# A change to a kernel

A Trainium2 kernel in raw Bass. Each change is traced through the code before it is run; then its result is given, and at the end why.

## The inputs

From the reference program:

~~~python
kernel_name = 'mk_cond_seq_d4_seqx_r4_9128f4'
~~~

The reference program's inputs, by name, type and shape:

~~~text
x: float32 [64, 64, 256]
cond_1024: float32 [64, 256]
fside_BxSx3_0: float32 [64, 64, 3]
L0_cond_W_mod: float32 [256, 1536]
L0_cond_b_mod: float32 [1536]
L0_cond_W_qkv: float32 [256, 3072]
L0_cond_W_out: float32 [1024, 256]
L0_cond_b_out: float32 [256]
L0_cond_W1: float32 [256, 1024]
L0_cond_b1: float32 [1024]
L0_cond_W2: float32 [1024, 256]
L0_cond_b2: float32 [256]
L1_cond_norm1_w: float32 [256]
L1_cond_qkv_w: float32 [768, 256]
L1_cond_q_norm_w: float32 [16]
L1_cond_k_norm_w: float32 [16]
L1_cond_proj_w: float32 [256, 256]
L1_cond_proj_b: float32 [256]
L1_cond_norm2_w: float32 [256]
L1_cond_w1: float32 [682, 256]
L1_cond_w3: float32 [682, 256]
L1_cond_w2: float32 [256, 682]
L1_cond_ada_w: float32 [1536, 256]
L1_cond_ada_b: float32 [1536]
L2_cond_in_proj_w: float32 [768, 256]
L2_cond_in_proj_b: float32 [768]
L2_cond_out_w: float32 [256, 256]
L2_cond_out_b: float32 [256]
L2_cond_mlp_w1: float32 [1024, 256]
L2_cond_mlp_b1: float32 [1024]
L2_cond_mlp_w2: float32 [256, 1024]
L2_cond_mlp_b2: float32 [256]
L2_cond_film_w: float32 [1536, 256]
L2_cond_film_b: float32 [1536]
L2_cond_tg_fc_w: float32 [1024, 256]
L2_cond_tg_fc_b: float32 [1024]
L2_cond_tg_out_w: float32 [256, 512]
L2_cond_tg_out_b: float32 [256]
L3_cond_ln_g: float32 [256]
L3_cond_ln_b: float32 [256]
L3_cond_W1: float32 [256, 256]
L3_cond_b1: float32 [256]
L3_cond_W2: float32 [256, 8192]
L3_cond_b2: float32 [8192]
~~~

## The kernel

This version passes the check below. Parts that the changes do not touch are left out, as marked.

~~~python
import numpy as np
import concourse.bass as bass
from concourse import mybir
from contextlib import ExitStack
F32 = mybir.dt.float32
F32R = mybir.dt.float32r
ACT = mybir.ActivationFunctionType
ALU = mybir.AluOpType
AXX = mybir.AxisListType.X
LN_EXP = "natural_log_exp_and_others"
P = 128
B, T, D = 64, 64, 256
N = B * T
DH = D // P
CH = 512
NCH = N // CH
CB = CH // T
TL = CH // P
NT = N // P
H = 16
PAIRS = H // 2
DH0 = 64
DH1 = 16
# ... lines 24 to 26 left out
RANK = 8
GB = P // RANK
CREDIT = 4
SH_A, SC_A, G_A, SH_M, SC_M, G_M = range(6)
class Count:
    def __init__(self, handle):
        self.h, self.base = handle, CREDIT
    def at(self, n):
        return n + self.base
    def passed(self, n):
        self.base += n
def cond_stack_kernel(nc, io):
    ctx = ExitStack()
    with ctx:
# ... lines 41 to 45 left out
        def count(name):
            c = Count(ctx.enter_context(nc.semaphore(name)))
            counts.append(c)
            return c
        X = sb("X", [P, DH, N])
        MOD = [sb(f"MOD{l}", [P, 6, DH, B]) for l in range(3)]
# ... lines 52 to 55 left out
        hmask4 = sb("hmask4", [P, 4])
        rope_c1 = sb("rope_c1", [P, NT, 12])
        rope_s1 = sb("rope_s1", [P, NT, 12])
        bias_cols = sb("bias_cols", [P, 34])
        BC = {"b_out0": 0, "b2_0": 2, "b_out1": 4, "b_out2": 6, "b2_2": 8, "b_tgo": 10, "b1_0": 12, "b1_2": 20, "zero": 28}
        tgb = sb("tgb", [P, 8])
        spare = sb("spare", [P, 2])
        BK = [pb(f"bank{i}", [P, 512]) for i in range(4)]
        S2 = pb("S2", [P, 2, 512])
        O2 = pb("O2", [P, 2, 512])
        f_xs, f_xh, f_xl, f_mean, f_d, f_dd, f_ss, f_sqh, f_sql, f_var, f_v, f_ln, f_rs = [
# ... lines 67 to 69 left out
        out_ready, out_taken, x_added = count("out_ready"), count("out_taken"), count("x_added")
        w_in, w_hi, w_lo, w_lp, w_lv = count("w_in"), count("w_hi"), count("w_lo"), count("w_lp"), count("w_lv")
        wt_in = [count(f"wt_in{i}") for i in range(3)]
        d_in = count("d_in")
        out_st = [count("out_st0"), count("out_st1")]
        q_ps, k_ps, v_ps = count("q_ps"), count("k_ps"), count("v_ps")
        q_sb, ka_sb, kd_sb, va_sb, vd_sb = [count(n) for n in ("q_sb", "ka_sb", "kd_sb", "va_sb", "vd_sb")]
        pj_free = [count("pj_free0"), count("pj_free1")]
        s_ready, s_max, s_sub, p_exp, p_sum, p_rec = [count(n) for n in ("s_ready", "s_max", "s_sub", "p_exp", "p_sum", "p_rec")]
        pt_ps, pt_sb, o_ps, o_sb, ot_ps, ot_hi, ot_lo = [
# ... lines 80 to 87 stand in the diff
        step_v, step_a, step_p = count("step_v"), count("step_a"), count("step_p")
        out_dma = count("out_dma")
        spare_done = count("spare_done")
        x_in = [count(f"x_in{i}") for i in range(3)]
        c_set, c_sil, c_ang, c_sin, wv_in = count("c_set"), count("c_sil"), count("c_ang"), count("c_sin"), count("wv_in")
# ... lines 93 to 97 left out
        with nc.Block() as block:
            @block.sync
            def _(sp):
# ... lines 101 to 111 left out
        def tok(c):
            return bass.ds(c * CH, CH)
        def place(name, shape, off, dt=F32):
            return nc.alloc_sbuf_tensor_at(name, shape, dt, offset=S0 + off)
# ... lines 116 to 118 left out
            def take(self, name, shape, dt=F32):
                size = 4
                for n in shape[1:]:
                    size *= n
                t = place(name, shape, self.off, dt)
                self.off += -(-size // 32) * 32
                assert self.off <= self.end, (name, self.off, self.end)
                return t
        class Weights:
# ... lines 128 to 143 left out
            def high(self, act, n):
                for i in range(self.n_hi, min(self.n_hi + n, len(self.pieces))):
                    g, first, hi, _, raw = self.pieces[i]
# ... lines 147 to 150 left out
            def low(self, eng, n):
                v = eng is nc.vector
                mine = [i for i in range(len(self.pieces)) if self.by_dve[i] == v]
                for i in mine[self.n_lo[v]:self.n_lo[v] + n]:
                    _, _, hi, lo, raw = self.pieces[i]
# ... lines 156 to 176 left out
        RT = place("RT", [P, DH, CH], 45056)
        R = 49152
        END = R + 116800
        class Front:
# ... lines 181 to 197 left out
            def at(self, c, n):
                return self.base[c] + n
# ... lines 200 to 245 left out
            def pool_h(self, pool, c, p):
# ... lines 247 to 254 left out
                for k in range(DH):
                    m = MOD[self.l][:, self.i_sh, k, bass.ds(c * CB, CB)].unsqueeze(2).to_broadcast([P, CB, T])
                    last = nc.gpsimd.tensor_tensor(H32[p][:, k].rearrange("p (b t) -> p b t", t=T),
# ... lines 258 to 262 left out
            def pe_mean(self, pe, c):
                if self.centred and self.whole(c):
                    self.x_ready(pe, c)
                    self.free_mean(self, pe, c)
                    for k in range(DH):
                        last = nc.tensor.matmul(self.mean_bank, mean_f[:], X[:, k, tok(c)], start=(k == 0), stop=(k == DH - 1))
                    last.then_inc(f_mean.h, 1)
                elif self.centred:
                    pe.wait_ge(f_xl.h, self.at(f_xl, c + 1))
                    self.free_mean(self, pe, c)
                    self._sum(self.mean_bank).then_inc(f_mean.h, 1)
# ... lines 274 to 277 left out
            def dve_d(self, dve, c):
                if self.centred:
                    dve.wait_ge(f_mean.h, self.at(f_mean, c + 1))
                    dve.wait_ge(f_h.h, self.at(f_h, c))
                    self.x_ready(dve, c)
                    nc.vector.tensor_tensor(Dv[:], X[:, :, tok(c)], self.mean_bank.unsqueeze(1).to_broadcast([P, DH, CH]),
                                            ALU.subtract).then_inc(f_d.h, 1)
# ... lines 285 to 313 left out
        def early(fr, nf, c, more):
            if more == 2:
                return fr, c + 2
            if nf is not None and nf.norm:
                return nf, c + 2 - NCH
            return None, None
# ... lines 320 to 332 left out
        def chunks(eng, body, unrolled=False):
            if unrolled:
                for c in range(NCH):
                    body(c, c % 2, 2 if c < NCH - 2 else NCH - 1 - c)
                return
            with eng.Fori(0, NCH // 2 - 1) as j:
                body(2 * j, 0, 2)
                body(2 * j + 1, 1, 2)
            body(NCH - 2, 0, 1)
            body(NCH - 1, 1, 0)
        def split3(out, w_hi_ap, w_lo_ap, x_hi, x_lo, first, last):
            nc.tensor.matmul(out, w_lo_ap, x_hi, start=first, stop=False)
            nc.tensor.matmul(out, w_hi_ap, x_lo, start=False, stop=False)
            return nc.tensor.matmul(out, w_hi_ap, x_hi, start=False, stop=last)
# ... lines 347 to 350 left out
        def residual_half(c, l, m, i_g, bcol, bank):
            nc.vector.scalar_tensor_tensor(
                out=RT[:, m].rearrange("p (b t) -> p b t", t=T), in0=bank[:, m].rearrange("p (b t) -> p b t", t=T),
                scalar=bias_cols[:, bcol + m:bcol + m + 1],
                in1=MOD[l][:, i_g, m, bass.ds(c * CB, CB)].unsqueeze(2).to_broadcast([P, CB, T]),
                op0=ALU.add, op1=ALU.mult).then_inc(out_taken.h, 1)
        def residual_pool(pool, c):
            pool.wait_ge(out_taken.h, out_taken.at(2 * c + 2))
            nc.gpsimd.tensor_tensor(spare[:, 0:1], RT[:, 0, 0:1], RT[:, 1, 0:1], ALU.add).then_inc(spare_done.h, 1)
            pool.wait_ge(spare_done.h, spare_done.at(1))
            nc.gpsimd.tensor_tensor(X[:, :, tok(c)], X[:, :, tok(c)], RT[:], ALU.add).then_inc(x_added.h, 1)
# ... lines 362 to 382 left out
        def attention0(st, nxt):
            if True:
                fr, nf, wt = st.front, nxt.front, nxt.weights
                WQK, WO, WV = st.WQK, st.WO, st.WV
# ... lines 387 to 393 left out
                VB = [work.take(f"VB0_{i}", [P, CB, 2, 2, DH0]) for i in range(2)]
# ... lines 395 to 522 left out
                def steps(step, residual):
                    def body(c, p, more):
                        for j in range(2, PAIRS):
                            step(c, j, p, more)
                        for j in range(2):
                            step(c + 1, j, 1 - p, more, tail=True)
                        residual(c)
                    return body
                def nxt(c, j, p):
                    return (c, j + 1, p) if j < PAIRS - 1 else (c + 1, 0, 1 - p)
                with nc.Block() as block:
# ... lines 534 to 651 left out
                    def _(act):
# ... lines 653 to 655 left out
                        for i, sign in enumerate((-1.0, 1.0)):
                            nc.scalar.activation(rope_s1[:].rearrange("p t (a i) -> p t a i", i=2)[:, :, :, i], an2[:], ACT.Sin,
                                                 scale=sign).then_inc(c_sin.h, 1)
# ... lines 659 to 672 left out
                        def step(c, j, p, more, tail=False, first=False):
# ... lines 674 to 685 left out
                            ahead = (not tail and (more or j < PAIRS - 1)) or (tail and more)
# ... lines 687 to 710 left out
                        step(0, 1, 0, 2, first=True)
                        chunks(act, steps(step, lambda c: None))
# ... lines 713 to 718 stand in the diff
                        dve.wait_ge(d_in.h, d_in.at(16 * n_small))
                        step_c(nc.vector.tensor_tensor(hmask4[:], hmask[:, 0:4], hmask[:, 4:8], ALU.add))
                        for f, w in enumerate(io["freqs"]):
                            step_c(nc.vector.tensor_scalar(ang[:, :, :, f], pos[:], w, None, ALU.mult))
# ... lines 723 to 750 left out
                        def step(c, j, p, more, tail=False, first=False):
# ... lines 752 to 770 left out
                            ahead = (not tail and (more or j < PAIRS - 1)) or (tail and more)
# ... lines 772 to 796 left out
                        def residual(c):
                            dve.wait_ge(out_ready.h, out_ready.at((c + 1) * PAIRS))
                            residual_dve(dve, c, 0, G_A, BC["b_out0"], O2)
# ... lines 800 to 808 left out
                    def _(pool):
# ... lines 810 to 820 left out
                        def body(c, p, more):
                            f, cc = early(fr, nf, c, more)
                            lf, lc, lp = late(fr, nf, c, p, more)
                            if not f.whole(cc):
                                f.pool_xs(pool, cc)
                            lf.pool_h(pool, lc, lp)
                            if not f.whole(cc):
                                f.pool_xl(pool, cc)
                            f.pool_ss(pool, cc)
                            f.pool_sql(pool, cc)
                            if not more:
                                wt.low(pool, wt.all())
                            residual_pool(pool, c)
# ... lines 834 to 856 left out
        def feed_forward(st, nxt, l, bcol_in, bcol_out, off_work, hyper=None):
            if True:
# ... lines 859 to 888 left out
                with nc.Block() as block:
# ... lines 890 to 987 left out
                    def _(dve):
# ... lines 989 to 1005 left out
                        def body(c, p, more):
# ... lines 1007 to 1041 left out
                    def _(pool):
                        def body(c, p, more):
                            f, cc = early(fr, nf, c, more)
                            lf, lc, lp = late(fr, nf, c, p, more)
                            full = f and f.centred and not f.whole(cc)
                            if full:
                                f.pool_xs(pool, cc)
                            if lf and lf.norm:
                                lf.pool_h(pool, lc, lp)
                            if more == 1 and wt:
                                wt.low(pool, 3)
                            if full:
                                f.pool_xl(pool, cc)
                            if f:
                                f.pool_ss(pool, cc)
                                f.pool_sql(pool, cc)
                            if more == 1 and wt:
                                wt.low(pool, wt.all())
                            if not more:
                                nxt.fills(pool)
                            residual_pool(pool, c)
# ... lines 1063 to 1072 left out
                if kind != "gelu":
                    g_mul.passed(n)
                out_taken.passed(2 * NCH)
        def attention12_plan(l):
            tag = f"a{l}"
            st = Stage(Front(l, SH_A, SC_A, l == 2, 1e-6, whole_mean=True), None)
# ... lines 1079 to 1097 stand in the diff
                        sp.dma_start(VBI[half * T:(half + 1) * T], io["l2_vrow"][half:half + 1].to_broadcast([T, PAIRS, DH1])).then_inc(d_in.h, 16)
                    sp.dma_start(RC[:], io["rope2"]).then_inc(d_in.h, 16)
            def fills(pool):
# ... lines 1101 to 1109 left out
        def attention12(st, nxt, l):
            if True:
                tag = f"a{l}"
                fr, nf, wt = st.front, nxt.front, nxt.weights
                WQK, WO, WV, WN, VBI, RC, VB = st.WQK, st.WO, st.WV, st.WN, st.VBI, st.RC, st.VB
# ... lines 1115 to 1120 left out
                work = Region(R, R + 43008)
                SQ = work.take("SQ" + tag, [P, 2 * H, DH1])
                SS = work.take("SS" + tag, [P, 4, 2 * H])
                QN = [work.take(f"QN{tag}{i}", [P, 2 * H, DH1]) for i in range(2)]
                RA = work.take("RA" + tag, [P, 2 * H, DH1])
                RB = work.take("RB" + tag, [P, 2 * H, DH1])
                QT = [work.take(f"QT{tag}{i}", [P, 2, P]) for i in range(2)]
                KB = [work.take(f"KB{tag}{i}", [P, 2, 2, 4, T]) for i in range(2)]
                SP = [work.take(f"SP{tag}{i}", [P, H, T]) for i in range(2)]
                PT = work.take("PT" + tag, [P, PAIRS, P])
# ... lines 1131 to 1143 stand in the diff
                    if not first:
                        pe.wait_ge(qk_n.h, qk_n.at(tt))
                    for i, (xp, wp) in enumerate(((0, 1), (1, 0), (0, 0))):
                        for k in range(DH):
                            last = nc.tensor.matmul(QKB[:], (HH, HL)[xp][p][:, k, t * P:(t + 1) * P], WQK[wp][:, k],
                                                    start=(i == 0 and k == 0), stop=(i == 2 and k == DH - 1))
                    last.then_inc(q_ps.h, 1)
                def pe_v(pe, tt, t, c, p, first):
# ... lines 1152 to 1159 left out
                    last.then_inc(v_ps.h, 1)
                def v_src(half):
                    return VBK[half * T:(half + 1) * T, 0:2 * P].rearrange("p (b r d) -> p b r d", b=2, r=PAIRS)
                def act_square(act, tt):
                    if l == 1:
                        act.wait_ge(q_ps.h, q_ps.at(tt + 1))
                        act.wait_ge(ss_sum.h, ss_sum.at(tt))
# ... lines 1167 to 1174 stand in the diff
                    act.wait_ge(v_ps.h, v_ps.at(tt + 1))
                    if l == 1:
                        if not (isinstance(tt, int) and tt < 2):
                            act.wait_ge(o_ps.h, o_ps.at(tt - 3))
                        nc.scalar.activation(VB[t][0:T, :, :, 0, 0:DH1], v_src(0), ACT.Copy).then_inc(va_sb.h, 1)
                def dve_v(dve, tt, t):
                    dve.wait_ge(v_ps.h, v_ps.at(tt + 1))
                    if not (isinstance(tt, int) and tt < 2):
                        dve.wait_ge(o_ps.h, o_ps.at(tt - 3))
                    if l == 2:
                        for half in range(2):
                            nc.vector.tensor_tensor(VB[t][half * T:(half + 1) * T, :, :, half, 0:DH1], v_src(half),
                                                    VBI[half * T:(half + 1) * T].unsqueeze(1).to_broadcast([T, 2, PAIRS, DH1]),
                                                    ALU.add).then_inc((va_sb, vd_sb)[half].h, 1)
                    else:
                        nc.vector.tensor_copy(VB[t][T:P, :, :, 1, 0:DH1], v_src(1)).then_inc(vd_sb.h, 1)
                def dve_sum(dve, tt):
# ... lines 1192 to 1206 stand in the diff
                    else:
                        dve.wait_ge(q_ps.h, q_ps.at(tt + 1))
                    if not (isinstance(tt, int) and tt < 2):
                        dve.wait_ge(t4_ps.h, t4_ps.at(tt - 1))
                    if l == 1:
                        nc.vector.tensor_tensor(QN[t % 2][:], qk, SS[:, 3].unsqueeze(2).to_broadcast([P, 2 * H, DH1]), ALU.mult).then_inc(qk_n.h, 1)
                    else:
                        nc.vector.tensor_tensor(QN[t % 2][:], qk, WN[:], ALU.add).then_inc(qk_n.h, 1)
                def pool_rope(pool, tt, t):
# ... lines 1216 to 1231 left out
                    pool.wait_ge(rc.h, rc.at(tt))
                    nc.gpsimd.tensor_tensor(RA[:, :, 0:n], q[:, :, 0:n], cs, ALU.mult).then_inc(ra.h, 1)
                    for o, a, s_ in halves:
                        nc.gpsimd.tensor_tensor(o, a, s_, ALU.mult).then_inc(rb.h, 1)
                    pool.wait_ge(ra.h, ra.at(tt + 1))
                    pool.wait_ge(rb.h, rb.at(2 * tt + 2))
# ... lines 1238 to 1250 stand in the diff
                        nxt.loads(sp)
                        wt.load_all(sp)
                        sp.wait_ge(d_in.h, d_in.at(n_d))
                    @block.tensor
                    def _(pe):
                        st.weights.ready(pe, st.weights.all())
                        pe.wait_ge(d_in.h, d_in.at(n_d))
                        def qk_t(pe, tt, t):
                            pe.wait_ge(rc.h, rc.at(tt + 1))
                            if not (isinstance(tt, int) and tt < 2):
                                pe.wait_ge(pt_sb.h, pt_sb.at(2 * tt - 3))
                            for g in range(4):
                                last = nc.tensor.transpose(TR_T4[:, g * P:(g + 1) * P], QN[t % 2][:, 8 * g:8 * g + 8].rearrange("p h d -> p (h d)"), ident[:])
                            last.then_inc(t4_ps.h, 1)
                        def weights_t(pe, tt, t, followed):
                            pe.wait_ge(p_exp.h, p_exp.at(tt + 1))
# ... lines 1267 to 1275 stand in the diff
                                last.then_inc(pt_ps.h, 1)
                        def weigh(pe, tt, t):
                            pe.wait_ge(va_sb.h, va_sb.at(tt + 1)); pe.wait_ge(vd_sb.h, vd_sb.at(tt + 1))
                            pe.wait_ge(o_sb.h, o_sb.at(tt))
                            w_ = 2 * (DH1 + 1)
                            for r in range(PAIRS):
                                if r % 4 == 0:
                                    pe.wait_ge(pt_sb.h, pt_sb.at(2 * tt + 1 + r // 4))
                                rp = pair_at(r)
                                for b in range(2):
# ... lines 1286 to 1320 stand in the diff
                                    for b in range(2):
                                        for z in range(2):
                                            rows = slice(z * 64, (z + 1) * 64)
                                            last = nc.tensor.matmul(SB_[b * T:(b + 1) * T, z, g * 4 * T:(g + 1) * 4 * T],
# ... lines 1325 to 1397 stand in the diff
                            if t == 2:
                                f.act_sqh(act, cc)
                            if t == 3 and more:
# ... lines 1401 to 1405 left out
                        for t in range(2):
                            act_square(act, t)
                            act_v(act, t, t)
                            act_root(act, t)
                        q_t(0, 0)
# ... lines 1411 to 1434 stand in the diff
                                dve.wait_ge(s_ready.h, s_ready.at(tt + 1))
                                sv = SB_[:].rearrange("p g (h k) -> p (g h) k", k=T)
                                nc.vector.tensor_reduce(mx[:, t % 2], sv, AXX, ALU.max).then_inc(s_max.h, 1)
                            if ahead(t, more, tail, 2):
                                dve_qk(dve, tt + 2, (t + 2) % TL)
                            if more or not tail:
# ... lines 1441 to 1453 stand in the diff
                                dve.wait_ge(o_ps.h, o_ps.at(tt))
                                ov = O.rearrange("p (h d) -> p h d", d=DH1 + 1)
                                nc.vector.reciprocal(rs[:], ov[:, :, DH1]).then_inc(p_rec.h, 1)
# ... lines 1457 to 1476 stand in the diff
                            dve_qk(dve, t, t)
                        spread_k(0, 0)
# ... lines 1479 to 1490 stand in the diff
                                pool_rope(pool, tt + 2, (t + 2) % TL)
# ... lines 1492 to 1497 stand in the diff
                                f.pool_sql(pool, cc)
                            if t == 3 and more:
                                f.pool_h(pool, cc, p)
# ... lines 1501 to 1517 stand in the diff
                b = Region(R + 16384, R + 32768)
                self.W2 = [a.take(f"w2_{i}", [P, 2, DH, 512]) for i in range(3)]
                self.As = a.take("As", [P, 2, DH, B, RANK])
                self.b2r = a.take("b2r", [P, D * RANK])
# ... lines 1522 to 1669 left out
        def low_rank(st):
            HB = CB // 2
            HT = HB * T
# ... lines 1673 to 1783 left out
def kernel(**a):
# ... lines 1785 to 1840 left out
    io = {k: nc.dram_tensor(k + "_dram", v.shape, F32, kind="ExternalInput").ap() for k, v in arrays.items()}
    io["out"] = nc.dram_tensor("out_dram", (D, N), F32, kind="ExternalOutput").ap()
    io["scrA"] = nc.dram_tensor("scrA_dram", (2, P, DH, B * RANK), F32, kind="Internal").ap()
    io["scrB"] = nc.dram_tensor("scrB_dram", (2, B, D * RANK), F32, kind="Internal").ap()
# ... lines 1845 to 1848 left out
~~~

## The check

Each version is built for the chip and then run in the instruction-level simulator with its race detector on. The run must end, and the outputs must be finite and agree with the reference within bounds. A version can fail by a data race, a semaphore race, a deadlock, NaN or inf, wrong values, a read of memory that it has not written, or a refusal by the build. The simulator fills memory that was never written with NaN and refuses most reads of bytes that still belong to an earlier tile.

## Change 1, to the kernel above

~~~diff
--- before.py
+++ after.py
@@ -80,8 +80,8 @@
             count(n) for n in ("pt_ps", "pt_sb", "o_ps", "o_sb", "ot_ps", "ot_hi", "ot_lo")]
         a_ps, g_act, g_hi, g_lo, g_used, g_mul, g_act2 = [
             count(n) for n in ("a_ps", "g_act", "g_hi", "g_lo", "g_used", "g_mul", "g_act2")]
-        t4_ps, sq_sb, ss_sum, ss_eps, ss_ln, ss_exp, ss_n1, ss_n2, ss_r = [
-            count(n) for n in ("t4_ps", "sq_sb", "ss_sum", "ss_eps", "ss_ln", "ss_exp", "ss_n1", "ss_n2", "ss_r")]
+        t4_ps, sq_sb, ss_sum, ss_ln, ss_exp, ss_n1, ss_n2, ss_r = [
+            count(n) for n in ("t4_ps", "sq_sb", "ss_sum", "ss_ln", "ss_exp", "ss_n1", "ss_n2", "ss_r")]
         qk_n, qk_w, ra, rb, rc, tr_free0, tr_free1 = [
             count(n) for n in ("qk_n", "qk_w", "ra", "rb", "rc", "tr_free0", "tr_free1")]
         tr_free = [tr_free0, tr_free1]
@@ -713,6 +713,7 @@
                     @block.vector
                     def _(dve):
                         step_c = seq(dve, step_v)
+                        step_c(nc.vector.memset(spare[:, 1:2], 1e-6))
                         nc.vector.memset(mean_f[:], 1.0 / D).then_inc(c_set.h, 1)
                         dve.wait_ge(c_set.h, c_set.at(1))
                         nc.vector.tensor_copy(mean_w[:], mean_f[:]).then_inc(c_set.h, 1)
@@ -1079,19 +1080,18 @@
             res = Region(R + 57344, R + 83456)
             WQK = st.WQK = [res.take(f"WQK{tag}_{i}", [P, DH, 2 * D], F32R) for i in range(2)]
             WQKf = place(f"WQK{tag}_f", [P, DH, 2 * D], res.off - DH * 2 * D * 4)
-            WO = st.WO = [res.take(f"WO{tag}_{i}", [P, DH, D], F32R) for i in range(2)]
-            WOf = place(f"WO{tag}_f", [P, DH, D], res.off - DH * D * 4)
+            WO = st.WO = res.take(f"WO{tag}", [P, DH, D])
             WV = st.WV = res.take("WV" + tag, [P, DH, 2, P])
             WN = st.WN = res.take("WN" + tag, [P, 2 * H, DH1])
             VBI = st.VBI = res.take("VBI" + tag, [P, PAIRS, DH1])
             RC = st.RC = res.take("RC" + tag, [P, 2, DH1])
             VB = st.VB = [res.take(f"VB{tag}{i}", [P, 2, PAIRS, 2, DH1 + 1]) for i in range(TL)]
             w = io[f"l{l}_wqk"]
-            groups = [[(w[k * P:(k + 1) * P, :], WQK[0][:, k], WQK[1][:, k], WQKf[:, k]) for k in range(DH)]
-                      + [(io[f"l{l}_wo"].rearrange("(k p) n -> p k n", p=P), WO[0][:], WO[1][:], WOf[:])]]
+            groups = [[(w[k * P:(k + 1) * P, :], WQK[0][:, k], WQK[1][:, k], WQKf[:, k]) for k in range(DH)]]
             st.weights = Weights(groups)
             def loads(sp):
                 sp.dma_start(WV[:], io[f"l{l}_wv"].rearrange("(k p) (a n) -> p k a n", p=P, a=2)).then_inc(d_in.h, 16)
+                sp.dma_start(WO[:], io[f"l{l}_wo"].rearrange("(k p) n -> p k n", p=P)).then_inc(d_in.h, 16)
                 sp.dma_start(WN[:], io[f"l{l}_qkrow"].rearrange("(o h) d -> o h d", o=1).to_broadcast([P, 2 * H, DH1])).then_inc(d_in.h, 16)
                 if l == 2:
                     for half in range(2):
@@ -1131,13 +1131,14 @@
                 mx = work.take("mx" + tag, [P, 2, H])
                 rs = work.take("rs" + tag, [P, H])
                 OT = work.take("OT" + tag, [P, H, DH1])
-                OH = work.take("OH" + tag, [P, DH, CH], F32R)
-                OL = work.take("OL" + tag, [P, DH, CH], F32R)
+                OS = [work.take(f"OS{tag}{i}", [P, DH, P]) for i in range(2)]
+                RTs = [RT, work.take("RT" + tag, [P, DH, CH])]
                 QKB, VBK, TR, O = BK[0], BK[1], (BK[2], BK[3]), O2[:, 0, 0:PAIRS * 2 * (DH1 + 1)]
+                PJ = O2[:, 1, 0:DH * P].rearrange("p (m t) -> p m t", m=DH)
                 TR_PA, TR_PB, TR_T4, TR_TO = TR[0], TR[1], TR[0], TR[1]
                 def pair_at(r):
                     return 4 * ((r // 2) % 2) + 2 * (r // 4) + r % 2
-                n_d = 32 if l == 1 else 80
+                n_d = 48 if l == 1 else 96
                 def pe_proj(pe, tt, t, c, p, first):
                     if t == 0:
                         pe.wait_ge(f_hl.h, fr.at(f_hl, c + 1))
@@ -1167,8 +1168,8 @@
                         nc.scalar.activation(SQ[:].rearrange("p h d -> p (h d)"), QKB[:], ACT.Square).then_inc(sq_sb.h, 1)
                 def act_root(act, tt):
                     if l == 1:
-                        act.wait_ge(ss_eps.h, ss_eps.at(tt + 1))
-                        nc.scalar.activation(SS[:, 1], SS[:, 0], ACT.Ln).then_inc(ss_ln.h, 1)
+                        act.wait_ge(ss_sum.h, ss_sum.at(tt + 1))
+                        nc.scalar.activation(SS[:, 1], SS[:, 0], ACT.Ln, bias=spare[:, 1:2], scale=1.0 / DH1).then_inc(ss_ln.h, 1)
                         act.wait_ge(ss_ln.h, ss_ln.at(tt + 1))
                         nc.scalar.activation(SS[:, 1], SS[:, 1], ACT.Exp, scale=-0.5).then_inc(ss_exp.h, 1)
                 def act_v(act, tt, t):
@@ -1192,15 +1193,13 @@
                     if l == 1:
                         dve.wait_ge(sq_sb.h, sq_sb.at(tt + 1))
                         nc.vector.tensor_reduce(SS[:, 0], SQ[:], AXX, ALU.add).then_inc(ss_sum.h, 1)
-                        dve.wait_ge(ss_sum.h, ss_sum.at(tt + 1))
-                        nc.vector.tensor_scalar(SS[:, 0], SS[:, 0], 1.0 / DH1, 1e-6, ALU.mult, ALU.add).then_inc(ss_eps.h, 1)
                 def dve_qk(dve, tt, t):
                     qk = QKB[:].rearrange("p (h d) -> p h d", d=DH1)
                     if l == 1:
                         dve.wait_ge(ss_exp.h, ss_exp.at(tt + 1))
-                        nc.vector.scalar_tensor_tensor(out=SS[:, 2], in0=SS[:, 1], scalar=-0.5, in1=SS[:, 1], op0=ALU.mult, op1=ALU.mult).then_inc(ss_n1.h, 1)
+                        nc.vector.scalar_tensor_tensor(out=SS[:, 2], in0=SS[:, 1], scalar=-0.5 / DH1, in1=SS[:, 1], op0=ALU.mult, op1=ALU.mult).then_inc(ss_n1.h, 1)
                         dve.wait_ge(ss_n1.h, ss_n1.at(tt + 1))
-                        nc.vector.tensor_tensor(SS[:, 2], SS[:, 2], SS[:, 0], ALU.mult).then_inc(ss_n2.h, 1)
+                        nc.vector.scalar_tensor_tensor(out=SS[:, 2], in0=SS[:, 0], scalar=1e-6 * DH1, in1=SS[:, 2], op0=ALU.add, op1=ALU.mult).then_inc(ss_n2.h, 1)
                         dve.wait_ge(ss_n2.h, ss_n2.at(tt + 1))
                         nc.vector.scalar_tensor_tensor(out=SS[:, 3], in0=SS[:, 2], scalar=1.5, in1=SS[:, 1], op0=ALU.add, op1=ALU.mult).then_inc(ss_r.h, 1)
                         dve.wait_ge(ss_r.h, ss_r.at(tt + 1))
@@ -1238,13 +1237,20 @@
                     nc.gpsimd.tensor_tensor(q[:, :, 0:n], RA[:, :, 0:n], RB[:, :, 0:n], ALU.add).then_inc(rc.h, 1)
                 def ahead(t, more, tail, n):
                     return more >= 1 if tail else t + n < TL or more >= 1
-                def steps(step, end):
+                def steps(eng, step):
                     def body(c, p, more):
                         for t in range(1, TL):
                             step(c, t, p, more)
                         step(c + 1, 0, 1 - p, more, tail=True)
-                        end(c, more)
-                    return body
+                    body(0, 0, 2)
+                    with eng.Fori(0, NCH // 2 - 2) as j:
+                        body(2 * j + 1, 1, 2)
+                        body(2 * j + 2, 0, 2)
+                    body(NCH - 3, 1, 2)
+                    body(NCH - 2, 0, 1)
+                    body(NCH - 1, 1, 0)
+                def past(tt, n):
+                    return not isinstance(tt, int) or tt >= n
                 with nc.Block() as block:
                     @block.sync
                     def _(sp):
@@ -1267,9 +1273,9 @@
                             for i, bank in enumerate((TR_PA, TR_PB)):
                                 if i == 0:
                                     if followed:
-                                        pe.wait_ge(q_sb.h, q_sb.at(tt + 2)); pe.wait_ge(kd_sb.h, kd_sb.at(tt + 2))
+                                        pe.wait_ge(ka_sb.h, ka_sb.at(tt + 2)); pe.wait_ge(kd_sb.h, kd_sb.at(tt + 2))
                                 else:
-                                    pe.wait_ge(ot_lo.h, ot_lo.at(tt if t == 0 else tt - 1))
+                                    pe.wait_ge(ot_hi.h, ot_hi.at(tt - 1))
                                 for r in range(4):
                                     last = nc.tensor.transpose(bank[:, r * P:(r + 1) * P],
                                                                SP[t % 2][:, 8 * i + 2 * r:8 * i + 2 * r + 2].rearrange("p h k -> p (h k)"), ident[:])
@@ -1286,35 +1292,29 @@
                                     last = nc.tensor.matmul(O[b * T:(b + 1) * T, rp * w_:(rp + 1) * w_], PT[:, r, b * T:(b + 1) * T],
                                                             VB[t][:, b, rp].rearrange("p a d -> p (a d)"), start=True, stop=True)
                             last.then_inc(o_ps.h, 1)
-                        def out_t(pe, tt, t, back):
+                        def out_t(pe, tt):
                             pe.wait_ge(o_sb.h, o_sb.at(tt + 1))
-                            if back == 2:
-                                pe.wait_ge(pt_sb.h, pt_sb.at(2 * tt + 4))
+                            if isinstance(tt, int) and tt == NT - 1:
+                                pe.wait_ge(ot_hi.h, ot_hi.at(tt))
                             else:
-                                pe.wait_ge(ot_lo.h, ot_lo.at(tt))
+                                pe.wait_ge(pt_sb.h, pt_sb.at(2 * min(tt + 2, NT) if isinstance(tt, int) else 2 * tt + 4))
                             for g in range(DH):
                                 last = nc.tensor.transpose(TR_TO[:, g * P:(g + 1) * P], OT[:, 8 * g:8 * g + 8].rearrange("p h d -> p (h d)"), ident[:])
                             last.then_inc(ot_ps.h, 1)
-                        def project(m, half):
-                            cols = slice(half * CH // 2, (half + 1) * CH // 2)
-                            for k in range(DH):
-                                last = split3(O2[:, m, cols], WO[0][:, k, m * P:(m + 1) * P], WO[1][:, k, m * P:(m + 1) * P],
-                                              OH[:, k, cols], OL[:, k, cols], k == 0, k == DH - 1)
-                            return last
-                        def project_rest(c, more):
-                            pe.wait_ge(o_sb.h, o_sb.at(TL * (c + 1)))
-                            project(0, 0)
-                            pe.wait_ge(ot_hi.h, ot_hi.at(TL * (c + 1)))
-                            pe.wait_ge(ot_lo.h, ot_lo.at(TL * (c + 1)))
-                            for m in (1, 0):
-                                project(m, 1).then_inc(out_ready.h, 1)
+                        def project(tt, t):
+                            pe.wait_ge(ot_hi.h, ot_hi.at(tt + 1))
+                            pe.wait_ge(out_taken.h, out_taken.at(2 * tt))
+                            for m in range(DH):
+                                for k in range(DH):
+                                    last = nc.tensor.matmul(PJ[:, m], WO[:, k, m * P:(m + 1) * P], OS[t % 2][:, k], start=(k == 0), stop=(k == DH - 1))
+                            last.then_inc(out_ready.h, 1)
                         def step(c, t, p, more, tail=False, first=False):
                             tt = c * TL + t
                             if ahead(t, more, tail, 2):
                                 pe_proj(pe, tt + 2, (t + 2) % TL, c + (t + 2) // TL, (p + (t + 2) // TL) % 2, False)
                             if more or not tail:
                                 pe.wait_ge(q_sb.h, q_sb.at(tt + 1))
-                                pe.wait_ge(kd_sb.h, kd_sb.at(tt + 1))
+                                pe.wait_ge(ka_sb.h, ka_sb.at(tt + 1)); pe.wait_ge(kd_sb.h, kd_sb.at(tt + 1))
                                 pe.wait_ge(s_sub.h, s_sub.at(tt))
                                 pe.sem_inc(s_go.h, 1)
                                 for g in range(2):
@@ -1325,73 +1325,77 @@
                                                                     QT[t % 2][rows, g, b * T:(b + 1) * T],
                                                                     KB[t % 2][rows, g, b].rearrange("p h k -> p (h k)"), start=True, stop=True)
                                 last.then_inc(s_ready.h, 1)
+                            f, cc = early(fr, nf, c, more)
+                            if t == 1:
+                                pe.wait_ge(out_taken.h, out_taken.at(2 * (tt - 2)))
+                                f.pe_mean(pe, cc)
                             if t == 3:
-                                f, cc = early(fr, nf, c, more)
+                                pe.wait_ge(out_taken.h, out_taken.at(2 * (tt - 2)))
                                 f.pe_var(pe, cc)
                             prev = (t - 1) % TL
                             if not first:
                                 weights_t(pe, tt - 1, prev, more or not tail)
                             if ahead(t, more, tail, 1):
                                 qk_t(pe, tt + 1, (t + 1) % TL)
-                            if t != 1 and not first:
-                                out_t(pe, tt - 2, (t - 2) % TL, 2)
+                            if past(tt, 2):
+                                out_t(pe, tt - 2)
                             if ahead(t, more, tail, 2):
                                 pe_v(pe, tt + 2, (t + 2) % TL, c + (t + 2) // TL, (p + (t + 2) // TL) % 2, False)
                             if not first:
-                                if t == 1:
-                                    pe.wait_ge(out_taken.h, out_taken.at(2 * c))
                                 weigh(pe, tt - 1, prev)
-                            if t == 1:
-                                f, cc = early(fr, nf, c, more)
-                                f.pe_mean(pe, cc)
-                            if tail:
-                                pe.wait_ge(ot_hi.h, ot_hi.at(tt - 2)); pe.wait_ge(ot_lo.h, ot_lo.at(tt - 2))
-                                f, cc = early(fr, nf, c - 1, more)
-                                pe.wait_ge(f_v.h, f.at(f_v, cc + 1))
-                                project(1, 0)
-                                out_t(pe, tt - 1, prev, 1)
+                            if past(tt, 2):
+                                if t == 1 and f.centred:
+                                    pe.wait_ge(f_d.h, f.at(f_d, cc + 1))
+                                if t == 3:
+                                    pe.wait_ge(f_v.h, f.at(f_v, cc + 1))
+                                project(tt - 2, t)
                         for t in range(2):
                             pe_proj(pe, t, t, 0, 0, t == 0)
                             pe_v(pe, t, t, 0, 0, t == 0)
                         qk_t(pe, 0, 0)
                         step(0, 0, 0, 2, first=True)
-                        chunks(pe, steps(step, project_rest))
+                        steps(pe, step)
+                        out_t(pe, NT - 1)
+                        project(NT - 1, 1)
                     @block.scalar
                     def _(act):
                         nc.scalar.preload_act_table_set(LN_EXP)
                         act.wait_ge(step_p.h, step_p.at(2 * TL))
-                        def oh(tt, t, c):
+                        def oh(tt, t):
                             act.wait_ge(ot_ps.h, ot_ps.at(tt + 1))
-                            if t == 0:
-                                act.wait_ge(out_ready.h, out_ready.at(2 * c))
-                            nc.scalar.activation(OH[:, :, t * P:(t + 1) * P], TR_TO[:, 0:2 * P].rearrange("p (g q) -> p g q", g=2),
-                                                 ACT.Copy).then_inc(ot_hi.h, 1)
+                            act.wait_ge(out_ready.h, out_ready.at(tt - 1))
+                            nc.scalar.activation(OS[t % 2][:], TR_TO[:, 0:2 * P].rearrange("p (g q) -> p g q", g=2), ACT.Copy).then_inc(ot_hi.h, 1)
                         def q_t(tt, t):
                             act.wait_ge(t4_ps.h, t4_ps.at(tt + 1))
                             act.wait_ge(s_ready.h, s_ready.at(tt - 1))
                             nc.scalar.activation(QT[t % 2][:], TR_T4[:, 0:2 * P].rearrange("p (g q) -> p g q", g=2), ACT.Copy).then_inc(q_sb.h, 1)
+                            src = TR_T4[:, 2 * P:4 * P].rearrange("p (gb k) -> p gb k", k=T)
+                            kb = KB[t % 2][:].rearrange("p g b h k -> p (g b) h k")
+                            nc.scalar.activation(kb[:, :, 2], src, ACT.Copy, scale=hmask4[:, 2:3])
+                            nc.scalar.activation(kb[:, :, 3], src, ACT.Copy, scale=hmask4[:, 3:4]).then_inc(ka_sb.h, 1)
                         def step(c, t, p, more, tail=False, first=False):
                             tt = c * TL + t
                             prev = (t - 1) % TL
                             if ahead(t, more, tail, 2):
                                 act_square(act, tt + 2)
-                                act_root(act, tt + 2)
+                                if t != 0:
+                                    act_root(act, tt + 2)
                             if not first:
                                 for i, bank in enumerate((TR_PA, TR_PB)):
                                     act.wait_ge(pt_ps.h, pt_ps.at(2 * tt - 1 + i))
                                     act.wait_ge(o_ps.h, o_ps.at(tt - 1))
                                     nc.scalar.activation(PT[:, 4 * i:4 * i + 4].rearrange("p r q -> p (r q)"), bank[:], ACT.Copy).then_inc(pt_sb.h, 1)
+                            if ahead(t, more, tail, 2) and t == 0:
+                                act_root(act, tt + 2)
                             if ahead(t, more, tail, 1):
                                 q_t(tt + 1, (t + 1) % TL)
-                            if t != 1 and not first:
-                                oh(tt - 2, (t - 2) % TL, c)
+                            if past(tt, 2):
+                                oh(tt - 2, t)
                             if more or not tail:
                                 act.wait_ge(s_sub.h, s_sub.at(tt + 1))
                                 nc.scalar.activation(SP[t % 2][:], SP[t % 2][:], ACT.Exp, scale=DH1 ** -0.5).then_inc(p_exp.h, 1)
                             if ahead(t, more, tail, 2):
                                 act_v(act, tt + 2, (t + 2) % TL)
-                            if tail:
-                                oh(tt - 1, prev, c)
                             f, cc = early(fr, nf, c - 1 if tail else c, more)
                             if t == 1:
                                 f.act_square(act, cc)
@@ -1411,24 +1415,34 @@
                         fr.act_rstd(act, 1)
                         step(0, 0, 0, 2, first=True)
                         fr.act_hh(act, 1, 1)
-                        chunks(act, steps(step, lambda c, more: None))
+                        steps(act, step)
+                        oh(NT - 1, 1)
                     @block.vector
                     def _(dve):
                         dve.wait_ge(step_p.h, step_p.at(2 * TL))
                         dve.wait_ge(d_in.h, d_in.at(n_d))
                         def spread_k(tt, t):
-                            dve.wait_ge(q_sb.h, q_sb.at(tt + 1))
+                            dve.wait_ge(ka_sb.h, ka_sb.at(tt + 1))
                             dve.wait_ge(s_ready.h, s_ready.at(tt - 1))
                             src = TR_T4[:, 2 * P:4 * P].rearrange("p (gb k) -> p gb k", k=T)
-                            nc.vector.tensor_tensor(KB[t % 2][:].rearrange("p g b h k -> p (g b) h k"), src.unsqueeze(2).to_broadcast([P, 4, 4, T]),
-                                                    hmask4[:].unsqueeze(1).unsqueeze(3).to_broadcast([P, 4, 4, T]), ALU.mult).then_inc(kd_sb.h, 1)
-                        def ol(tt, t):
-                            dve.wait_ge(ot_hi.h, ot_hi.at(tt + 1))
-                            nc.vector.tensor_tensor(OL[:, :, t * P:(t + 1) * P], TR_TO[:, 0:2 * P].rearrange("p (g q) -> p g q", g=2),
-                                                    OH[:, :, t * P:(t + 1) * P].bitcast(F32), ALU.subtract).then_inc(ot_lo.h, 1)
+                            nc.vector.tensor_tensor(KB[t % 2][:].rearrange("p g b h k -> p (g b) h k")[:, :, 0:2], src.unsqueeze(2).to_broadcast([P, 4, 2, T]),
+                                                    hmask4[:, 0:2].unsqueeze(1).unsqueeze(3).to_broadcast([P, 4, 2, T]), ALU.mult).then_inc(kd_sb.h, 1)
+                        def residual(tt, t, c, p):
+                            dve.wait_ge(out_ready.h, out_ready.at(tt + 1))
+                            if t == 0:
+                                dve.wait_ge(x_added.h, x_added.at(c - 1))
+                            n = P // T
+                            for m in range(DH):
+                                nc.vector.scalar_tensor_tensor(
+                                    out=RTs[p][:, m, t * P:(t + 1) * P].rearrange("p (b k) -> p b k", k=T), in0=PJ[:, m].rearrange("p (b k) -> p b k", k=T),
+                                    scalar=bias_cols[:, BC[f"b_out{l}"] + m:BC[f"b_out{l}"] + m + 1],
+                                    in1=MOD[l][:, G_A, m, bass.ds(tt * n, n)].unsqueeze(2).to_broadcast([P, n, T]),
+                                    op0=ALU.add, op1=ALU.mult).then_inc(out_taken.h, 1)
                         def step(c, t, p, more, tail=False, first=False):
                             tt = c * TL + t
-                            prev = (t - 1) % TL
+                            if past(tt, 3):
+                                back = int(t < 3)
+                                residual(tt - 3, (t - 3) % TL, c - back, (p - back) % 2)
                             if ahead(t, more, tail, 2):
                                 dve_sum(dve, tt + 2)
                             if more or not tail:
@@ -1441,13 +1455,13 @@
                                 dve.wait_ge(s_max.h, s_max.at(tt + 1))
                                 dve.wait_ge(pt_ps.h, pt_ps.at(2 * tt - 2))
                                 nc.vector.tensor_tensor(SP[t % 2][:], sv, mx[:, t % 2].unsqueeze(2).to_broadcast([P, H, T]), ALU.subtract).then_inc(s_sub.h, 1)
+                            f, cc = early(fr, nf, c - 1 if tail else c, more)
+                            if t == 1:
+                                f.dve_d(dve, cc)
                             if t == 3:
-                                f, cc = early(fr, nf, c, more)
                                 f.dve_v(dve, cc)
                             if ahead(t, more, tail, 1):
                                 spread_k(tt + 1, (t + 1) % TL)
-                            if t != 1 and not first:
-                                ol(tt - 2, (t - 2) % TL)
                             if ahead(t, more, tail, 2):
                                 dve_v(dve, tt + 2, (t + 2) % TL)
                             if not first:
@@ -1457,20 +1471,10 @@
                                 dve.wait_ge(p_rec.h, p_rec.at(tt))
                                 dve.wait_ge(ot_ps.h, ot_ps.at(tt - 1))
                                 nc.vector.tensor_tensor(OT[:], ov[:, :, 0:DH1], rs[:].unsqueeze(2).to_broadcast([P, H, DH1]), ALU.mult).then_inc(o_sb.h, 1)
-                            if tail:
-                                ol(tt - 1, prev)
-                            f, cc = early(fr, nf, c - 1 if tail else c, more)
-                            if t == 1:
-                                f.dve_d(dve, cc)
                             if t == 3 and more:
                                 f.dve_norm(dve, cc)
                             if tail and more:
                                 f.dve_hl(dve, cc, 1 - p)
-                        def residual(c, more):
-                            dve.wait_ge(x_added.h, x_added.at(c))
-                            for i, m in enumerate((1, 0)):
-                                dve.wait_ge(out_ready.h, out_ready.at(2 * c + i + 1))
-                                residual_half(c, l, m, G_A, BC[f"b_out{l}"], O2)
                         for t in range(2):
                             dve_sum(dve, t)
                             dve_v(dve, t, t)
@@ -1479,12 +1483,17 @@
                         step(0, 0, 0, 2, first=True)
                         fr.dve_norm(dve, 1)
                         fr.dve_hl(dve, 1, 1)
-                        chunks(dve, steps(step, residual))
+                        steps(dve, step)
+                        for tt in (NT - 2, NT - 1):
+                            residual(tt, tt % TL, NCH - 1, 1)
                     @block.gpsimd
                     def _(pool):
                         pool.wait_ge(d_in.h, d_in.at(n_d))
                         for t in range(2):
                             pool_rope(pool, t, t)
+                        def add(c, p):
+                            pool.wait_ge(out_taken.h, out_taken.at(2 * TL * (c + 1)))
+                            nc.gpsimd.tensor_tensor(X[:, :, tok(c)], X[:, :, tok(c)], RTs[p][:], ALU.add).then_inc(x_added.h, 1)
                         def step(c, t, p, more, tail=False, first=False):
                             tt = c * TL + t
                             if ahead(t, more, tail, 2):
@@ -1492,6 +1501,8 @@
                             f, cc = early(fr, nf, c - 1 if tail else c, more)
                             if first:
                                 fr.pool_h(pool, 1, 1)
+                            if tail and past(tt, 2 * TL):
+                                add(c - 2, p)
                             if t == 1:
                                 f.pool_ss(pool, cc)
                             if t == 2:
@@ -1501,17 +1512,18 @@
                             if more < 2 and not first:
                                 wt.low(pool, 2)
                         step(0, 0, 0, 2, first=True)
-                        chunks(pool, steps(step, lambda c, more: residual_pool(pool, c)))
+                        steps(pool, step)
+                        add(NCH - 1, 1)
                 d_in.passed(n_d); step_p.passed(2 * TL); step_a.passed(TL)
-                for c in (q_ps, v_ps, t4_ps, q_sb, va_sb, vd_sb, qk_n, rc, ra, s_ready, s_max, s_sub, p_exp, p_rec, o_ps, o_sb, ot_ps, ot_hi, ot_lo):
+                for c in (q_ps, v_ps, t4_ps, q_sb, va_sb, vd_sb, qk_n, rc, ra, s_ready, s_max, s_sub, p_exp, p_rec, o_ps, o_sb, ot_ps, ot_hi):
                     c.passed(NT)
-                kd_sb.passed(NT)
+                ka_sb.passed(NT); kd_sb.passed(NT)
                 for c in (pt_ps, pt_sb, rb):
                     c.passed(2 * NT)
                 if l == 1:
-                    for c in (qk_w, sq_sb, ss_sum, ss_eps, ss_ln, ss_exp, ss_n1, ss_n2, ss_r):
+                    for c in (qk_w, sq_sb, ss_sum, ss_ln, ss_exp, ss_n1, ss_n2, ss_r):
                         c.passed(NT)
-                out_ready.passed(2 * NCH); out_taken.passed(2 * NCH); x_added.passed(NCH)
+                out_ready.passed(NT); out_taken.passed(2 * NT); x_added.passed(NCH)
         class Hyper:
             def __init__(self):
                 a = Region(R + 73856, END)
~~~

### Trace

1. The hunks, in order.
- `ss_eps` is dropped from the counts.
- `spare[:, 1:2]` gets a 1e-6 memset through `step_c`.
- `WO` becomes one plain F32 tile loaded on `d_in`, outside `Weights`.
- `OH`/`OL` become `OS[2]` and a second residual tile `RTs[1]`; `PJ` is 256 columns of `O2[:, 1]`; `n_d` is 48 or 96.
- The Ln takes scale and bias, and the Newton constants change.
- `steps` unrolls chunks 0, 5, 6 and 7, with a `Fori` over 1 to 4.
- PE projects per 128 tokens; ACT writes half of `KB`; DVE takes residuals three tiles late; Pool adds one chunk late.
- The `passed` totals change.

2. Space in `work`, in bytes.
- SQ 2048, SS 512, QN 4096, RA and RB 4096, QT 2048: 12800.
- KB 8192, SP 8192, PT 4096: 33280.
- mx 128, rs 64, OT 1024, OS 2048, RT 4096: 40640, under 43008.
- `res` shrinks by 2048.

3. Is `WO` loaded before use? `loads` adds one DMA of 16: 32 becomes 48 and 80 becomes 96. PE runs `pe.wait_ge(d_in.h, d_in.at(n_d))` before anything. WO and WV now start 4096 and 2048 bytes lower, in what was WO's hi/lo space. In the printed `sync` block, `wt.load_all(sp)` followed `nxt.loads(sp)` directly. The load order in the feed-forward stage is left out.

4. Newton arithmetic. ACT gives y = exp(-0.5 ln(sum/16 + 1e-6)). DVE forms -0.5/16·y², then (sum + 1.6e-5) times that, which is -0.5·(mean + eps)·y². The last line, (1.5 + that)·y, is the same step as before. `SS[:, 0]` is read by Ln and by n2. The next `dve_sum` follows `dve_qk`, which waited `ss_exp` and `ss_n2`, so neither reader is overtaken.

5. `spare[:, 1:2]` is written in attention0 and read by ACT in layer 1, many cross-engine waits later. Pool's printed dummy writes only column 0. Whether a left-out line counts `step_v` by a constant cannot be seen.

6. Loop indices. NCH is 8, so `Fori(0, 2)` gives bodies 1, 2, 3 and 4, with 0 before and 5, 6, 7 after; the parities match. The `more` values are 2 through 5, then 1 and 0, as in `chunks`.

7. Pool's add. The tail of body(1) is step(2, 0, 0): tt = 8, so add(0, 0). The tail of body(0) has tt = 4 and `past(4, 8)` is false. The tail of body(7) is step(8, 0, 0): add(6, 0), then add(7, 1). Every chunk is added once. add(0) waits for 8 residual halves, which are tiles 0 to 3. DVE takes tile 3 in step 6, so the wait can be met.

8. Can a residual overwrite `RTs[p]` too early? Chunk c's tile 0 waits `x_added.at(c - 1)`, that is, adds 0 to c-2. add(c-2) sits in step (c, 0) and this residual in step (c, 3), so there is no cycle. At t = 0 the arguments are c+1 and 1-p with back = 1, giving c and p. The old dummy on `spare` carried no ordering beyond `out_taken`, which the new add also waits for.

9. The `OS` ring. oh(tt-2, t) writes `OS[t % 2]` and project(tt-2, t) reads the same slot. oh waits `out_ready.at(tt - 3)`, so project(tt-4), the last reader, is done. The ending oh(31, 1) and project(31, 1) pair with slot 33 % 2 = 1.

10. Bank `TR_TO`/`TR_PB`. out_t(tt-2) waits `pt_sb.at(2*tt)`: both copies of weights tt-1 are out. At tt = 32 the `min` gives 64. out_t(31) waits `ot_hi.at(31)`, so oh(30) has read. weights_t(tt-1) waits `ot_hi.at(tt-2)`, which covers oh(tt-3), the last tenant.

11. Bank `TR_T4`. DVE's `spread_k` now waits `ka_sb`, whose increment is on ACT's last read. The Trainium skill's PSUM page makes two engines reading one bank × quadrant a collision, so this order matters. The QT copy and the first KB copy precede that increment on ACT, which the skill calls strict FIFO. PE scores wait both `ka_sb` and `kd_sb`, and weights_t waits both for tt+1. ACT and DVE write disjoint heads, 2:4 and 0:2, each after `s_ready.at(tt - 1)`.

12. `PJ` against mean and variance. The bank aliases are left out, so sharing of `O2[:, 1]` is assumed as the worst case. At t = 1 and t = 3 PE waits `out_taken.at(2*(tt-2))`, so residual(tt-3) has read PJ. project then waits `f_d` or `f_v`. Does tt = 1 escape? `past(1, 2)` is false, so the `f_d` wait is skipped there. The next project is in step 2, after out_t(0) waits `o_sb.at(1)`. That OT write follows `dve_d` on DVE's FIFO, so mean has been read. Within project, the group for m = 0 is complete before the first matmul of m = 1 clears the bank's bits, and data stay.

13. Deadlock, middle trip tt = 8, t = 0. DVE starts with residual(5), needing project(5) in PE step 7, which needs oh(5) in ACT step 7. ACT delays `act_root(10)` behind the PT copies. Those need PE weights_t(7), which needs p_exp(7), q/k of tile 8 and oh(5), all from step 7. So `dve_qk(10)` gets `ss_exp`. At t = 1, `dve_d` waits for PE's mean, which precedes weights_t on PE; PE's `f_d` wait comes just before project, which is last in its step. At t = 3, variance inputs come from t = 1 and 2.

14. The end. project(30) waits 60 halves, which residual(29) in DVE step 32 supplies; project(31) waits 62, from residual(30) in DVE's closing loop. Totals: out_ready 32, out_taken 64, x_added 8, as in the `passed` lines; `ka_sb` is now passed by NT, and `ot_lo` no longer advances in this stage.

15. Operands. The KB activations read PSUM [P, 4, 64] with a [P, 1] scale. The residual has one PSUM tensor input. `bass.ds(tt * 2, 2)` reaches 64 at tile 31, equal to B. WO and OS are both F32.

16. Forecast. No fault follows from the printed lines. The riskiest access is PE writing `PJ` in a bank that mean and variance may use; the waits on `out_taken`, `f_d`, `f_v`, and at the first tile `o_sb`, close it. What remains open is the left-out `step_v` accounting and the feed-forward load timing. A pass is expected.

Verdict before the run: it passes the check (chance of passing: 80 in 100).

### Result

The version passed the check. It also gave the right result on a Trainium2 chip.

## Why change 1 passed

A near version deadlocked:

~~~text
DeadlockException: Deadlock detected!
simulate(): machine quiescent with 12 timeline(s) still parked — deadlock:
  Core 0: PE waits for ACT, ACT waits for PE.
  The program has branches, so an instruction said to be still to come may never run.
  Core 0: PE is stuck at I-8704 (Matmult, kernel.py:1299): pt_sb (Sem152) is 132 and must be >= 134. ACT I-15056 (Activation, kernel.py:1384) would add 1, but comes 137 instructions after I-9594, where ACT is stuck; 47 more instructions would add to it.
[cut]
~~~

From that version to this one:

~~~diff
--- before.py
+++ after.py
@@ -1295,5 +1295,8 @@
                         def out_t(pe, tt):
                             pe.wait_ge(o_sb.h, o_sb.at(tt + 1))
-                            pe.wait_ge(pt_sb.h, pt_sb.at(2 * tt + 4))
+                            if isinstance(tt, int) and tt == NT - 1:
+                                pe.wait_ge(ot_hi.h, ot_hi.at(tt))
+                            else:
+                                pe.wait_ge(pt_sb.h, pt_sb.at(2 * min(tt + 2, NT) if isinstance(tt, int) else 2 * tt + 4))
                             for g in range(DH):
                                 last = nc.tensor.transpose(TR_TO[:, g * P:(g + 1) * P], OT[:, 8 * g:8 * g + 8].rearrange("p h d -> p (h d)"), ident[:])
~~~

The line most likely to break is the last output transpose. After `steps(pe, step)`, PE issues `out_t(pe, NT - 1)`, tile 31, outside any step. In the near version it waited `pt_sb.at(2 * tt + 4)`, that is 66 increments. ACT makes two per tile, 64 in the stage (`c.passed(2 * NT)`).

The message fits: 134 - 66 gives a base of 68, and the value found, 132, is 68 + 64, so every copy of the stage had been made. The next increment named, `I-15056`, comes 137 instructions after the place where ACT is stuck. That stuck instruction is likely `oh(NT - 1, 1)`, which waits for the `ot_ps` increment of this same `out_t`; the message does not print its line. A wait for an increment that sits behind the consumer of the waiting instruction's own result can never be met: the rule comes from the code and the message.

Now tile 31 waits `ot_hi.at(tt)`, 31 copies. `oh(30)` in ACT's step 32 supplies the last, and it needs `out_t(30)`, which waits 64, and `out_ready.at(29)`, which `project(28)` in PE's step 30 supplies. That also keeps the bank `TR_TO` safe: `oh(30)` has read it, and PE had already waited for all 64 `pt_sb` copies. The `min` changes no value here, since tiles up to 30 never exceed 64. The chip run gave the right result too.

The trace in hindsight. The forecast was right. Step 10 decided it: it took `out_t(31)` by its own branch and found `oh(30)` done, but it argued safety of the bank, not that a 66th `pt_sb` increment does not exist in the stage. Steps 13 and 14 tested other waits for deadlock and skipped this one; step 16 ranked `PJ` as riskiest instead.

Step 3 is false in "WO and WV now start 4096 and 2048 bytes lower": `WO` keeps the start of the old `WO[0]`; `WV` and the tiles after it move lower, by 2048.

Steps 3, 5 and 12 left doubts on left-out lines: load timing, `step_v` counting, bank aliases. The passing runs show no failure from them.

To carry over. When a pipelined step is drained by an extra call after the loop, put the last tile index into each of its waits and compare with the stage's total of increments; a look-ahead count such as `2 * tt + 4` can exceed it.
